# Reordering of the last three tiles on the tensor, scalar and vector engines

A Trainium2 kernel in raw Bass, reviewed for correctness before it was run.

## The reference

~~~python
import numpy as np
import jax
import jax.numpy as jnp
def _softmax(x, axis=-1):
    return jax.nn.softmax(x, axis=axis)
def _gelu(x):
    return jax.nn.gelu(x, approximate=True)
def _silu(x):
    return jax.nn.silu(x)
def _sigmoid(x):
    return jax.nn.sigmoid(x)
def _layernorm(x, axis=-1, eps=1e-05):
    m = jnp.mean(x, axis=axis, keepdims=True)
    v = jnp.var(x, axis=axis, keepdims=True)
    return (x - m) / jnp.sqrt(v + eps)
def _scatter_add(tgt, idx, src, axis=0):
    return tgt.at[idx].add(src)
def _segment_sum(src, seg, n):
    return jax.ops.segment_sum(src, seg, n)
kernel_name = 'mk_flamingo_gated_d1_seqx_r2_99710b'
def setup_inputs(seed: int=0):
    np.random.seed(seed)
    _w = jnp.asarray
    def _rec_inputs():
        import jax
        import jax.numpy as jnp
        _rk = jax.random.key(seed)
        x = -0.000125 + 0.9999 * jax.random.normal(jax.random.fold_in(_rk, 1), (4, 2048, 512), jnp.float32)
        _lenS = 2048 - jax.random.randint(jax.random.fold_in(_rk, 7), (4,), 0, max(1, 2048 // 4) + 1, jnp.int32)
        _lenS2 = 77 - jax.random.randint(jax.random.fold_in(_rk, 8), (4,), 0, max(1, 77 // 4) + 1, jnp.int32)
        _ctx_1024P = jax.random.normal(jax.random.fold_in(_rk, 11), (4, 16, 512), jnp.float32)
        _ctx_1024c = jax.random.dirichlet(jax.random.fold_in(_rk, 511), 0.3 * jnp.ones((16,), jnp.float32), (4, 77))
        _ctx_1024t = jnp.einsum('bsk,bkd->bsd', _ctx_1024c, _ctx_1024P)
        _ctx_1024t = _ctx_1024t * jax.lax.rsqrt(jnp.mean(jnp.square(_ctx_1024t)) + 1e-12) * 0.953939
        ctx_1024 = 4.13588e-05 + 0.999923 * (_ctx_1024t + 0.3 * jax.random.normal(jax.random.fold_in(_rk, 611), (4, 77, 512), jnp.float32))
        _g = jax.random.normal(jax.random.fold_in(_rk, 9001), (2, 1), jnp.float32)
        _g = jnp.sign(_g) * jnp.maximum(jnp.abs(_g), 1.0) + (_g == 0) * 1.0
        g_xattn = _g[0]
        g_ffn = _g[1]
        return (x, ctx_1024, g_xattn, g_ffn)
    x, ctx_1024, g_xattn, g_ffn = _rec_inputs()
    def _L0_xattn_setup():
        import jax, jax.numpy as jnp
        import numpy as np
        key = jax.random.key(seed)
        k1, k2 = jax.random.split(key)
        hidden_states = jax.random.normal(k1, (8, 2048, 512), dtype=jnp.float32)
        visual_hidden_state = jax.random.normal(k2, (8, 512, 512), dtype=jnp.float32)
        return {'hidden_states': hidden_states, 'visual_hidden_state': visual_hidden_state}
    _L0_xattn_all = _L0_xattn_setup()
    _L0_xattn_in = {k: v for k, v in _L0_xattn_all.items() if k in ()}
    del _L0_xattn_all
    def _L0_ffn_setup():
        import jax, jax.numpy as jnp
        import numpy as np
        ALPHA = 1.0
        key = jax.random.key(seed)
        ks = jax.random.split(key, 7)
        B, S, IN, OUT = (8, 4096, 512, 512)
        RANK, DDIM, UDIM = (4, 100, 50)
        return {'hidden_states': jax.random.normal(ks[0], (B, S, IN), dtype=jnp.float32), 'W': jax.random.normal(ks[1], (OUT, IN), dtype=jnp.float32) * 0.02, 'b': jax.random.normal(ks[2], (OUT,), dtype=jnp.float32) * 0.02, 'lora_down': jax.random.normal(ks[3], (RANK, DDIM), dtype=jnp.float32) * 0.1, 'lora_up': jax.random.normal(ks[4], (UDIM, RANK), dtype=jnp.float32) * 0.1, 'down_aux': jax.random.normal(ks[5], (DDIM, IN), dtype=jnp.float32) * 0.03, 'up_aux': jax.random.normal(ks[6], (OUT, UDIM), dtype=jnp.float32) * 0.03}
    _L0_ffn_all = _L0_ffn_setup()
    _L0_ffn_in = {k: v for k, v in _L0_ffn_all.items() if k in ('W', 'b', 'lora_down', 'lora_up', 'down_aux', 'up_aux')}
    del _L0_ffn_all
    return {'x': x, 'ctx_1024': ctx_1024, 'g_xattn': g_xattn, 'g_ffn': g_ffn, 'L0_ffn_W': _L0_ffn_in['W'], 'L0_ffn_b': _L0_ffn_in['b'], 'L0_ffn_lora_down': _L0_ffn_in['lora_down'], 'L0_ffn_lora_up': _L0_ffn_in['lora_up'], 'L0_ffn_down_aux': _L0_ffn_in['down_aux'], 'L0_ffn_up_aux': _L0_ffn_in['up_aux']}
def reference(x, ctx_1024, g_xattn, g_ffn, L0_ffn_W, L0_ffn_b, L0_ffn_lora_down, L0_ffn_lora_up, L0_ffn_down_aux, L0_ffn_up_aux):
    import jax
    import jax.numpy as jnp
    def _L0_xattn_ref(hidden_states, visual_hidden_state):
        import jax, jax.numpy as jnp
        import numpy as np
        fusion_scores = jnp.einsum('bsd,bvd->bsv', hidden_states, visual_hidden_state)
        fusion_probs = jax.nn.softmax(fusion_scores, axis=-1)
        fusion_output = jnp.einsum('bsv,bvd->bsd', fusion_probs, visual_hidden_state)
        return fusion_output
    def _L0_ffn_ref(hidden_states, W, b, lora_down, lora_up, down_aux, up_aux):
        import jax, jax.numpy as jnp
        import numpy as np
        ALPHA = 1.0
        lilora_weight = up_aux @ (lora_up @ (lora_down @ down_aux))
        base = jnp.einsum('bsi,oi->bso', hidden_states, W) + b
        delta = jnp.einsum('bsi,oi->bso', hidden_states, lilora_weight)
        return base + ALPHA * delta
    x = x + jnp.tanh(g_xattn[0]) * _L0_xattn_ref(_layernorm(x, axis=-1), ctx_1024)
    x = x + jnp.tanh(g_ffn[0]) * _L0_ffn_ref(_layernorm(x, axis=-1), L0_ffn_W, L0_ffn_b, L0_ffn_lora_down, L0_ffn_lora_up, L0_ffn_down_aux, L0_ffn_up_aux)
    return x
_drawn_inputs = setup_inputs
def setup_inputs(seed=0):
    import zlib
    import numpy as np
    out = dict(_drawn_inputs(seed))
    spreads = {}
    factors = {'L0_ffn_b': 4.324,
     'L0_ffn_lora_down': 3.111,
     'L0_ffn_lora_up': 3.38,
     'L0_ffn_down_aux': 3.202,
     'L0_ffn_up_aux': 3.347}
    for name, (base, spread) in spreads.items():
        noise = np.random.default_rng([zlib.crc32(name.encode()), seed]).standard_normal(out[name].shape)
        drawn = base * np.exp(spread * noise) if base else spread * noise
        out[name] = jnp.asarray(drawn.astype(out[name].dtype))
    for name, factor in factors.items():
        out[name] = (out[name] * factor).astype(out[name].dtype)
    return out
~~~

## The kernel before

This version passed the check below.

Parts that the change does not touch are left out, as marked.

~~~python
from contextlib import ExitStack
import concourse.bass as bass
from concourse import mybir
F32 = mybir.dt.float32
F32R = mybir.dt.float32r
ALU = mybir.AluOpType
ACT = mybir.ActivationFunctionType
AX = mybir.AxisListType
P = 128
EPS = 1e-5
XRING = 8
UNIT = 2
ORING = 4
TRING = 4
YRING = 3
def build_kernel(nc, x, xt_in, ctx_in, W, b, low_in, low_out, out):
    B, S, D = x.shape
    V = ctx_in.shape[1]
    LR = low_in.shape[1] - D
    U = low_out.shape[0]
    LQ = 32
    KC = D // P
    TB = S // P
    T = B * TB
    HB = XRING
    STATS, ROWS, CENTRE, TURN, PRODUCT, TAKE, SWITCH = HB, HB + 1, HB + 2, HB + 3, HB + 4, HB + 5, 2 * HB - 1
    H = D // 2
    VP = V + 1
    Q = P // 2
    R = VP - Q
    K0 = 96 + R
    DMAS = 5
    FIRST = DMAS + 1
    TAIL = 48
    PACK = (VP, V + TAIL, 2 * V - TAIL)
    BY = 16
# ... lines 37 to 39 left out
    with ExitStack() as stack:
        def sb(name, shape, dt=F32):
            return stack.enter_context(nc.sbuf_tensor(name, shape, dt))
        def ps(name, shape, dt=F32):
            return stack.enter_context(nc.psum_tensor(name, shape, dt))
        def sem(name):
            return stack.enter_context(nc.semaphore(name))
# ... lines 47 to 177 left out
        def _(sp):
# ... lines 179 to 260 left out
            NU = TB // UNIT
# ... lines 262 to 286 left out
                sp.wait_ge(out_ready, T + h)
                sp.dma_start(out_units[T // UNIT - 1][:, 1, h * H:(h + 1) * H],
                             o_sb[:, (T - 1) % ORING, h * H:(h + 1) * H]).then_inc(st_o[-1], 16)
            for i, s in enumerate(st_o):
                sp.wait_ge(s, 16 * (T // ORING) + (32 if i == len(st_o) - 1 else 0))
        @block.gpsimd
        def _(pool):
            pool.memset(ident[:, :], 0.0).then_inc(ident_ok, 1)
            pool.memset(half_neg[:, :], -0.5).then_inc(ident_ok, 1)
            pool.memset(eps[:, :], EPS).then_inc(ident_ok, 1)
            pool.wait_ge(ident_ok, 3)
            pool.affine_select(out=ident[:, :], in_=ident[:, :], compare_op=ALU.not_equal, fill=1.0,
                               base=0, pattern=[[-1, P]], channel_multiplier=1).then_inc(ident_ok, 1)
            pool.memset(c_rows[0:1, :], 0.0).then_inc(row0_ok, 1)
            pool.memset(stacks[:, :, 0, :].bitcast(F32), 0.0).then_inc(zeroed, 1)
            pool.memset(wc[:, :, :, D + V:D + VP].bitcast(F32), 0.0).then_inc(zeroed, 1)
            def x_lo(t, k):
                if t == 0:
                    pool.wait_ge(x0_hi, 1)
                else:
                    pool.wait_ge(xh_ready, t)
                pool.tensor_tensor(xT[:, k % TRING, 1, :, :], xt_raw[:, k % XRING // UNIT, k % UNIT, :, :],
                                   xT[:, k % TRING, 0, :, :].bitcast(F32), ALU.subtract).then_inc(xl_ready, 1)
            def step(t, k):
                if t == T - 3:
                    x_lo(t + 2, k + 2)
                if real(t - 1) and real(t):
                    j, q = (k - 1) % 2, (k - 1) % 4
                    if first(t - 1, 1):
                        pool.wait_ge(biasg_ok, 1)
                    pool.wait_ge(x1_ready, t)
                    if not first(t, 5):
                        pool.wait_ge(out_ready, t - 4)
                    pool.tensor_tensor(x1_bias[:, q, :], x1[:, j, :], bias_g[:, :], ALU.add).then_inc(x1b_ready, 1)
                if not real(t):
                    if real(t + 2):
                        x_lo(t + 2, k + 2)
                q, a, b = (k + 2) % 4, 0 if real(t + 2) else 1, 2 if real(t - 1) else 1
                if real(t - 1):
                    pool.wait_ge(var1_ready, t)
                if real(t + 2):
                    pool.wait_ge(mv_ready, t + 3)
                pool.tensor_tensor(stat_eps[:, q, a:b], stat[:, q, 1 + a:1 + b], eps[:, a:b], ALU.add).then_inc(rs_own, 1)
                pool.wait_ge(rs_own, t + 3)
                pool.tensor_tensor(rs[:, q, a:b], stat_eps[:, q, a:b], half_neg[:, a:b], ALU.pow).then_inc(rs_ready, 1)
                if real(t) and t < T - 3:
                    x_lo(t + 2, k + 2)
            def prep(n, k):
                pass
            xt_landed(pool, 0, 0)
            pool.tensor_copy(xT[:, 0, 0, :, :], xt_raw[:, 0, 0, :, :]).then_inc(x0_hi, 1)
            for k in (-2, -1):
                step(k, k)
            pool.wait_ge(ld_b, 16)
            pool.tensor_scalar(bias_g[:, :], b_row[:, 0:D], tg[:, 1:2], None, ALU.mult).then_inc(biasg_ok, 1)
            all_tiles(step, prep)
        @block.scalar
        def _(act):
            act.dma_start(c_rows[1:VP, :], ctx_in[0]).then_inc(ld_ctx, 16)
            act.dma_start(low_out_sb[:, :], low_out).then_inc(ld_out, 16)
            load_w(act, 1)
            act.dma_start(xt_raw[:, 0, 0, :, :].rearrange("p c r -> p (c r)"), xt_in[0, :, 0:D]).then_inc(ld_first_xt, 16)
            def ctx_rows_hi(n):
                act.wait_ge(ld_ctx, 32 * n + 16)
                if n == 0:
                    act.wait_ge(row0_ok, 1)
                    act.wait_ge(tg_ok, 1)
                else:
                    act.wait_ge(stacked[(n - 1) % 2], stack_landed(n - 1))
                if n == 2:
                    act.wait_ge(stacked[0], 16 * (FIRST + 3))
                act.activation(v_hi[0:PACK[n], 0:D], c_rows[0:PACK[n], :], ACT.Copy, scale=tg[0:PACK[n], 0:1]).then_inc(v_hi_ok, 1)
            def ctx_product_hi(n):
                act.wait_ge(cw_mm, n + 1)
                act.activation(v_hi[0:PACK[n], D:2 * D], cw_ps(n), ACT.Copy, scale=tg[0:PACK[n], 0:1]).then_inc(v_hi_ok, 1)
            def prep(n, k):
                if k == TURN:
                    act.wait_ge(c_tr, n + 1)
                    act.activation(ct_part(n, 0), ct_ps(n), ACT.Copy).then_inc(ct_hi_ok, 1)
            def ctx_columns(n):
                act.wait_ge(s_ready, TB * n)
                act.wait_ge(ct_lo_ok, min(n, 2) + 1)
                for part in range(2):
                    if n == 2:
                        act.activation(wc[:, :, part, D:D + TAIL], ct[:, 1, part, :, V:V + TAIL].bitcast(F32), ACT.Copy)\
                            .then_inc(c_cols, 1)
                        act.activation(wc[:, :, part, D + TAIL:D + V], ct[:, 0, part, :, 0:V - TAIL].bitcast(F32), ACT.Copy)\
                            .then_inc(c_cols, 1)
                    else:
                        at = 0 if n == 1 else V - TAIL
                        act.activation(wc[:, :, part, D:D + V], ct[:, n % 2 if n == 1 else 0, part, :, at:at + V].bitcast(F32),
                                       ACT.Copy).then_inc(c_cols, 1)
            def x_hi(t, k):
                xt_landed(act, t, k)
                if not first(t, TRING):
                    act.wait_ge(x_done, t - TRING + 1)
                act.activation(xT[:, k % TRING, 0, :, :], xt_raw[:, k % XRING // UNIT, k % UNIT, :, :], ACT.Copy)\
                    .then_inc(xh_ready, 1)
            def p_hi(t, k):
                act.wait_ge(pt_ready, t + 1)
                act.activation(pT[0:96, k % 2, 0, :], p_transposed(k)[0:96, :], ACT.Copy).then_inc(pT_hi, 1)
                act.activation(pT[Q:P, k % 2, 1, :], p_transposed(k)[0:Q, :], ACT.Copy).then_inc(pT_hi, 1)
            def exponents(t, k):
                j = k % 2
                act.wait_ge(nmax_ready, t + 1)
                if first(t, 1):
                    act.wait_ge(expd_ok, 1)
                act.activation(expd[:, j, 0:V], scores(k), ACT.Exp, bias=neg_max[:, j:j + 1],
                               scale=rs[:, k % 4, 0:1], accum_out=e_sum[:, j:j + 1]).then_inc(exp_done, 1)
            def probabilities(t, k):
                j = k % 2
                act.wait_ge(inv_ready, t + 1)
                act.activation(p_ext[:, j, 1:1 + 2 * V].rearrange("p (a v) -> p a v", a=2), twice(k), ACT.Copy,
                               scale=e_inv[:, j:j + 1]).then_inc(p_ready, 1)
            def variance(t, k):
                s = (k + 3) % 4
                act.wait_ge(nmean_ready, t + 1)
                act.activation(squares[:, k % 2, :], x1[:, k % 2, :], ACT.Square, bias=x1_nmean[:, k % 2:k % 2 + 1],
                               scale=D ** -0.5, accum_out=stat[:, s, 2:3]).then_inc(var1_ready, 1)
            def first_product_hi():
                act.wait_ge(cw_mm, 1)
                act.wait_ge(zeroed, 1)
                act.wait_ge(row_gate_ok, 1)
                act.activation(stacks[0:VP, 0, 0, D:2 * D], cw_ps(0), ACT.Copy, scale=tg_row[0:VP, 0:1]).then_inc(first_hi, 1)
            def first_product_copies():
                act.wait_ge(first_hi, 1)
                act.activation(stacks[0:Q, 0, 1, D:2 * D], stacks[0:Q, 0, 0, D:2 * D].bitcast(F32), ACT.Copy)\
                    .then_inc(first_hi, 1)
                act.activation(stacks[96:K0, 0, 0, D:2 * D], stacks[Q:VP, 0, 0, D:2 * D].bitcast(F32), ACT.Copy)\
                    .then_inc(first_hi, 1)
            def step(t, k):
                if real(t - 1):
                    p_hi(t - 1, k - 1)
                if t == T - 3:
                    x_hi(t + 2, k + 2)
                if switches(t, SWITCH):
                    ctx_columns(t // TB + 1)
                exponents(t, k)
                if t == 0:
                    first_product_hi()
                probabilities(t, k)
                if t == 0:
                    first_product_copies()
                if t < T - 3:
                    x_hi(t + 2, k + 2)
                if real(t - 1):
                    variance(t - 1, k - 1)
                if packs(t, STATS):
                    ctx_rows_hi(t // TB + 1)
                if packs(t, TAKE):
                    ctx_product_hi(t // TB + 1)
            def last_tiles():
                p_hi(T - 3, T - 3)
                exponents(T - 2, T - 2)
                probabilities(T - 2, T - 2)
                exponents(T - 1, T - 1)
                p_hi(T - 2, T - 2)
                probabilities(T - 1, T - 1)
                variance(T - 3, T - 3)
                p_hi(T - 1, T - 1)
                variance(T - 2, T - 2)
                variance(T - 1, T - 1)
            act.wait_ge(low_mm, 1)
            act.activation(dn_st[:, :], a_ps[0:LR, :], ACT.Copy).then_inc(dn_hi_ok, 1)
            act.wait_ge(low_mm, 2)
            act.activation(up_st[:, :], up_bank(), ACT.Copy).then_inc(up_hi_ok, 1)
            prep(0, TURN)
            act.wait_ge(ct_hi_ok, 1)
            act.activation(wc[:, :, 0, D:D + V], ct_part(0, 0)[:, :, 1:VP].bitcast(F32), ACT.Copy).then_inc(c_cols, 1)
            act.wait_ge(ld_w[0], 16)
            act.activation(tg[:, :], w_all[:, 0:2], ACT.Tanh).then_inc(tg_ok, 1)
            act.wait_ge(tg_ok, 1)
            act.activation(tg_row[:, :], tg[:, 0:1], ACT.Copy).then_inc(row_gate, 1)
            for c in range(KC):
                act.wait_ge(w_tr, c + 1)
                act.activation(wc[:, c, 0, 0:D], w_bank(c), ACT.Copy, scale=tg[:, 1:2]).then_inc(w_hi_ok, 1)
            ctx_rows_hi(0)
            x_hi(1, 1)
            all_tiles(step, prep, T - 2)
            last_tiles()
        @block.tensor
        def _(pe):
            def stay_busy(count):
                for _ in range(count):
                    pe.matmul(y_ps[:, 0, 1, 0:P], ident[:, :], ident[:, :], start=True, stop=True)
            pe.wait_ge(ident_ok, 4)
            stay_busy(8)
            pe.wait_ge(ld_in, 16)
            pe.matmul(a_ps[0:LR, :], low_in_sb[:, 0:LR], low_in_sb[:, LR:LR + D], start=True, stop=True)\
                .then_inc(low_mm, 1)
            def prep(n, k):
                if k == TURN:
                    pe.wait_ge(c_centred, n + 1)
                    if n:
                        pe.wait_ge(v_lo_ok, 2 * n)
                    for c in range(KC):
                        mm = pe.transpose(ct_ps(n)[:, c, :], c_cent[0:PACK[n], c * P:(c + 1) * P], ident[0:PACK[n], 0:PACK[n]])
                    mm.then_inc(c_tr, 1)
                if k == PRODUCT:
                    pe.wait_ge(ct_hi_ok, n + 1)
                    pe.wait_ge(ct_lo_ok, n + 1)
                    m = 0
                    for c in range(KC):
                        for lhs, rhs in ((0, 0), (0, 1), (1, 0)):
                            mm = pe.matmul(cw_ps(n), ct_part(n, lhs)[:, c, :], wc[:, c, rhs, 0:D],
                                           start=(m == 0), stop=(m == 3 * KC - 1))
                            m += 1
                    mm.then_inc(cw_mm, 1)
            def x_product(t, k, h, chunks):
                n = H if h == 0 else H + VP
                for c in chunks:
                    for part, w in ((0, 0), (0, 1), (1, 0)):
                        mm = pe.matmul(y_half(k, h)[:, 0:n], xT[:, k % TRING, part, c, :], wc[:, c, w, h * H:h * H + n],
                                       start=(c == 0 and part == 0 and w == 0),
                                       stop=(c == KC - 1 and part == 1), skip_group_check=True)
                if chunks[-1] == KC - 1:
                    mm.then_inc(s_ready if h == 1 else x_done, 1)
            def cw_part(c, lhs, rhs):
                return pe.matmul(cw_ps(0), ct_part(0, lhs)[:, c, :], wc[:, c, rhs, 0:D], start=(c == 0 and lhs == 0 and rhs == 0),
                                 stop=(c == KC - 1 and rhs == 1), skip_group_check=True)
            def score_part(c, part, w):
                return pe.matmul(y_half(0, 1)[:, 0:H + VP], xT[:, 0, part, c, :], wc[:, c, w, H:H + H + VP],
                                 start=(c == 0 and part == 0 and w == 0), stop=(c == KC - 1 and part == 1), skip_group_check=True)
            def first_scores():
                pe.wait_ge(x0_hi, 1)
                pe.wait_ge(c_cols, 2)
                pe.wait_ge(ct_lo_ok, 1)
                for c in range(KC):
                    pe.wait_ge(w_hi_ok, c + 1)
                    score_part(c, 0, 0)
                    cw_part(c, 0, 0)
                    cw_part(c, 1, 0)
                for c in range(KC):
                    pe.wait_ge(w_lo_ok, c + 1)
                    score_part(c, 0, 1)
                pe.wait_ge(xl_ready, 1)
                for c in range(KC):
                    mm = score_part(c, 1, 0)
                mm.then_inc(s_ready, 1)
                for c in range(KC):
                    mm = cw_part(c, 0, 1)
                mm.then_inc(cw_mm, 1)
            def p_transpose(t, k):
                if t == T - 1:
                    pe.wait_ge(last_mean, 1)
                pe.wait_ge(p_ready, min(2 * t + 2, 2 * T - 1))
                pe.matmul(p_transposed(k)[0:96, :], p_ext[:, k % 2, 0:96], ident[:, :],
                          is_transpose=True, start=(t == T - 2), stop=True, skip_group_check=True).then_inc(pt_ready, 1)
            def p_rows(t, k):
                pe.wait_ge(pT_hi, 2 * t + 2)
                pe.wait_ge(pT_lo, 2 * t + 2)
                pair = t // TB % 2
                if k % TB == 0:
                    pe.wait_ge(stacked[pair], stack_landed(t // TB))
                    if t == 0:
                        pe.wait_ge(first_hi, 3)
                        pe.wait_ge(first_lo, 1)
                if not first(t, 1) and t < T - 1:
                    pe.wait_ge(x1_ready, t)
                rows = (K0, P)
                for s in range(2):
                    mm = pe.matmul(a_bank(k), pT[0:rows[s], k % 2, s, :], stacks[0:rows[s], pair, s, 0:D],
                                   start=(s == 0), stop=(s == 1))
                mm.then_inc(a_ready, 1)
            def p_products(t, k):
                pair = t // TB % 2
                rows = (K0, P)
                for h in (1, 0):
                    for s in range(2):
                        mm = pe.matmul(y_half(k, h)[:, 0:H], pT[0:rows[s], k % 2, s, :],
                                       stacks[0:rows[s], pair, s, D + h * H:D + (h + 1) * H],
                                       start=False, stop=(s == 1), skip_group_check=True)
                mm.then_inc(y_ready, 1)
            def step(t, k):
                if t == 0:
                    first_scores()
                else:
                    pe.wait_ge(xl_ready, t + 1)
                    if not first(t, YRING):
                        pe.wait_ge(out_ready, t - YRING + 1)
                    if k % TB == 0:
                        pe.wait_ge(c_cols, columns_done(t // TB))
                    x_product(t, k, 1, range(0, 1))
                if real(t - 1):
                    p_transpose(t - 1, k - 1)
                if t:
                    x_product(t, k, 1, range(1, KC))
                x_product(t, k, 0, range(0, KC // 2))
                if real(t - 1):
                    p_rows(t - 1, k - 1)
                    p_products(t - 1, k - 1)
                x_product(t, k, 0, range(KC // 2, KC))
            def last_three():
                z, a, b = T - 3, T - 2, T - 1
                pe.wait_ge(xl_ready, a + 1)
                pe.wait_ge(out_ready, a - YRING + 1)
                x_product(a, a, 1, range(0, 1))
                p_transpose(z, z)
                x_product(a, a, 1, range(1, KC))
                pe.wait_ge(xl_ready, b + 1)
                pe.wait_ge(v_hi_ok, 5)
                pe.wait_ge(v_lo_ok, 6)
                x_product(b, b, 1, range(0, KC))
                p_rows(z, z)
                pe.wait_ge(out_ready, b - YRING + 1)
                p_transpose(a, a)
                p_products(z, z)
                x_product(a, a, 0, range(0, KC - 1))
                p_rows(a, a)
                p_transpose(b, b)
                x_product(a, a, 0, range(KC - 1, KC))
                p_products(a, a)
                x_product(b, b, 0, range(0, 1))
                p_rows(b, b)
                x_product(b, b, 0, range(1, KC))
                p_products(b, b)
            def w_transposes(c):
                pe.wait_ge(ld_w[c], 16)
                for o in range(KC):
                    pe.matmul(w_bank(c)[:, o * P:(o + 1) * P], w_part[:, c, o, :], ident[:, :],
                              is_transpose=True, start=(o == 0), stop=False, skip_group_check=True)
            def low_rank(c):
                pe.matmul(w_bank(c), dn_st[:, c * P:(c + 1) * P], up_st[:, :], start=False, stop=True,
                          skip_group_check=True).then_inc(w_tr, 1)
            pe.wait_ge(ld_out, 16)
            pe.matmul(up_bank(), low_out_sb[:, 0:LR], low_out_sb[:, LR:LR + D], start=True, stop=True)\
                .then_inc(low_mm, 1)
            prep(0, TURN)
            w_transposes(0)
            w_transposes(2)
            pe.wait_ge(dn_ok, 1)
            pe.wait_ge(up_ok, 1)
            low_rank(0)
            w_transposes(1)
            low_rank(1)
            low_rank(2)
            w_transposes(3)
            low_rank(3)
            all_tiles(step, prep, T - 2)
            last_three()
        @block.vector
        def _(dve):
            dve.memset(expd[:, :, :], 0.0).then_inc(expd_ok, 1)
            def ctx_rows_lo(n):
                dve.wait_ge(c_own, 2 * n + 1)
                dve.wait_ge(v_hi_ok, 2 * n if n else 1)
                m = PACK[n]
                dve.scalar_tensor_tensor(out=v_lo[0:m, 0:D], in0=c_rows[0:m, :], scalar=tg[0:m, 0:1],
                                         in1=v_hi[0:m, 0:D].bitcast(F32), op0=ALU.mult, op1=ALU.subtract)\
                    .then_inc(v_lo_ok, 1)
            def ctx_mean(n):
                dve.bn_aggr(c_mv[0:PACK[n], :], c_bn[0:PACK[n], :]).then_inc(c_own, 1)
            def prep(n, k):
                if k == STATS:
                    dve.wait_ge(ld_ctx, 32 * n + 16)
                    if n == 0:
                        dve.wait_ge(row0_ok, 1)
                    dve.bn_stats(c_bn[0:PACK[n], :], c_rows[0:PACK[n], :]).then_inc(c_own, 1)
                if k == ROWS:
                    ctx_rows_lo(n)
                    ctx_mean(n)
                if k == CENTRE:
                    dve.wait_ge(c_own, 2 * n + 2)
                    if n == 0:
                        dve.wait_ge(ident_ok, 4)
                        dve.tensor_scalar(c_cent[0:VP, :], c_rows[0:VP, :], c_mv[0:VP, 0:1], ident[0:VP, 0:1],
                                          ALU.subtract, ALU.add).then_inc(c_centred, 1)
                    else:
                        dve.tensor_scalar(c_cent[0:PACK[n], :], c_rows[0:PACK[n], :], c_mv[0:PACK[n], 0:1], None, ALU.subtract)\
                            .then_inc(c_centred, 1)
                if k == TURN:
                    dve.wait_ge(ct_hi_ok, n + 1)
                    dve.tensor_tensor(ct_part(n, 1), ct_ps(n), ct_part(n, 0).bitcast(F32), ALU.subtract)\
                        .then_inc(ct_lo_ok, 1)
                if k == TAKE:
                    dve.wait_ge(v_hi_ok, 2 * n + 1)
                    m = PACK[n]
                    dve.scalar_tensor_tensor(out=v_lo[0:m, D:2 * D], in0=cw_ps(n), scalar=tg[0:m, 0:1],
                                             in1=v_hi[0:m, D:2 * D].bitcast(F32), op0=ALU.mult, op1=ALU.subtract)\
                        .then_inc(v_lo_ok, 1)
            def row_stats(t, k):
                x_landed(dve, t, k)
                dve.bn_stats(bn[:, k % 2, :], x_sb[:, k % XRING, :]).then_inc(bn_ok, 1)
                dve.wait_ge(bn_ok, t + 1)
                dve.bn_aggr(stat[:, k % 4, 0:2], bn[:, k % 2, :]).then_inc(mv_ready, 1)
            def maxima(t, k):
                j = k % 2
                dve.wait_ge(s_ready, t + 1)
                dve.reduce_max(s_max[:, j:j + 1], scores(k), AX.X).then_inc(max_own, 1)
                dve.wait_ge(max_own, t + 1)
                dve.wait_ge(rs_ready, t + 1)
                dve.tensor_scalar(neg_max[:, j:j + 1], s_max[:, j:j + 1], rs[:, k % 4, 0:1], -1.0,
                                  ALU.mult, ALU.mult).then_inc(nmax_ready, 1)
                if not first(t, 2):
                    dve.wait_ge(pt_ready, t - 1)
                dve.tensor_scalar(p_ext[:, j, 0:1], stat[:, k % 4, 0:1], -1.0, None, ALU.mult)\
                    .then_inc(last_mean if t == T - 1 else p_ready, 1)
            def x1_rows(t, k):
                j = k % 2
                dve.wait_ge(a_ready, t + 1)
                if not first(t, 2):
                    dve.wait_ge(var1_ready, t - 1)
                    dve.wait_ge(x1b_ready, t - 1)
                dve.scalar_tensor_tensor(out=x1[:, j, :], in0=a_bank(k), scalar=1.0, in1=x_sb[:, k % XRING, :],
                                         op0=ALU.mult, op1=ALU.add, accum_out=x1_sum[:, j:j + 1])\
                    .then_inc(x1_ready, 1)
            def x1_mean(t, k):
                j = k % 2
                dve.wait_ge(x1_ready, t + 1)
                dve.tensor_scalar(x1_nmean[:, j:j + 1], x1_sum[:, j:j + 1], -D ** -1.5, None, ALU.mult)\
                    .then_inc(nmean_ready, 1)
            def inverse(t, k):
                j = k % 2
                dve.wait_ge(exp_done, t + 1)
                dve.reciprocal(e_inv[:, j:j + 1], e_sum[:, j:j + 1]).then_inc(inv_ready, 1)
            def p_lo(t, k):
                j, r = k % 2, p_transposed(k)
                dve.wait_ge(pT_hi, 2 * t + 1)
                dve.tensor_tensor(pT[96:K0, j, 0, :], r[Q:VP, :], pT[Q:VP, j, 0, :].bitcast(F32), ALU.subtract)\
                    .then_inc(pT_lo, 1)
                dve.wait_ge(pT_hi, 2 * t + 2)
                dve.tensor_tensor(pT[0:Q, j, 1, :], r[0:Q, :], pT[0:Q, j, 0, :].bitcast(F32), ALU.subtract)\
                    .then_inc(pT_lo, 1)
            def output(t, k):
                q = k % 4
                dve.wait_ge(y_ready, t + 1)
                dve.wait_ge(rs_ready, t + 4)
                if t == T - 1:
                    dve.wait_ge(last_x1b_ready, 1)
                else:
                    dve.wait_ge(x1b_ready, t + 1)
                if not first(t, ORING):
                    dve.wait_ge(st_o[q // UNIT], 16 * unit_turn(t, k, ORING))
                if t == T - 1:
                    for h in range(2):
                        cols = slice(h * H, (h + 1) * H)
                        dve.scalar_tensor_tensor(out=o_sb[:, q, cols], in0=y_half(k, h)[:, 0:H], scalar=rs[:, (k + 3) % 4, 1:2],
                                                 in1=x1_bias[:, q, cols], op0=ALU.mult, op1=ALU.add).then_inc(out_ready, 1)
                else:
                    dve.scalar_tensor_tensor(out=o_sb[:, q, :].rearrange("p (h d) -> p h d", h=2), in0=y_both(k),
                                             scalar=rs[:, (k + 3) % 4, 1:2],
                                             in1=x1_bias[:, q, :].rearrange("p (h d) -> p h d", h=2),
                                             op0=ALU.mult, op1=ALU.add).then_inc(out_ready, 1)
            def first_product_lo():
                dve.wait_ge(first_hi, 1)
                dve.scalar_tensor_tensor(out=v_lo[Q:VP, D:2 * D], in0=cw_ps(0)[Q:VP, :], scalar=tg_row[Q:VP, 0:1],
                                         in1=stacks[Q:VP, 0, 0, D:2 * D].bitcast(F32), op0=ALU.mult, op1=ALU.subtract)\
                    .then_inc(v_lo_ok, 1)
                dve.scalar_tensor_tensor(out=stacks[Q:P, 0, 1, D:2 * D], in0=cw_ps(0)[0:Q, :], scalar=tg_row[0:Q, 0:1],
                                         in1=stacks[0:Q, 0, 0, D:2 * D].bitcast(F32), op0=ALU.mult, op1=ALU.subtract)\
                    .then_inc(first_lo, 1)
            def step(t, k):
                maxima(t, k)
                if t == 0:
                    row_stats(1, 1)
                if real(t - 2):
                    output(t - 2, k - 2)
                inverse(t, k)
                if t == 0:
                    first_product_lo()
                if real(t - 1):
                    x1_rows(t - 1, k - 1)
                    x1_mean(t - 1, k - 1)
                row_stats(t + 2, k + 2)
                p_lo(t, k)
            def last_x1_bias():
                dve.wait_ge(biasg_ok, 1)
                dve.tensor_tensor(x1_bias[:, (T - 1) % 4, :], x1[:, (T - 1) % 2, :], bias_g[:, :], ALU.add).then_inc(last_x1b_ready, 1)
            def last_tiles():
                maxima(T - 2, T - 2)
                output(T - 4, T - 4)
                inverse(T - 2, T - 2)
                maxima(T - 1, T - 1)
                x1_rows(T - 3, T - 3)
                inverse(T - 1, T - 1)
                x1_mean(T - 3, T - 3)
                p_lo(T - 2, T - 2)
                x1_rows(T - 2, T - 2)
                p_lo(T - 1, T - 1)
                x1_mean(T - 2, T - 2)
                output(T - 3, T - 3)
                x1_rows(T - 1, T - 1)
                x1_mean(T - 1, T - 1)
                dve.wait_ge(x1_ready, T)
                last_x1_bias()
                output(T - 2, T - 2)
                output(T - 1, T - 1)
            prep(0, STATS)
            dve.wait_ge(c_own, 1)
            ctx_mean(0)
            prep(0, CENTRE)
            dve.wait_ge(dn_hi_ok, 1)
            dve.tensor_tensor(dn_st[2 * LQ:LR, :], a_ps[2 * LQ:LR, :], dn_st[2 * LQ:LR, :].bitcast(F32), ALU.subtract)\
                .then_inc(dn_ok, 1)
            dve.wait_ge(up_hi_ok, 1)
            dve.tensor_tensor(up_st[LQ:2 * LQ, :], up_bank()[LQ:2 * LQ, :], up_st[LQ:2 * LQ, :].bitcast(F32),
                              ALU.subtract).then_inc(up_ok, 1)
            prep(0, TURN)
            dve.tensor_tensor(wc[:, :, 1, D:D + V], ct_ps(0)[:, :, 1:VP], ct_part(0, 0)[:, :, 1:VP].bitcast(F32), ALU.subtract)\
                .then_inc(c_cols, 1)
            dve.wait_ge(row_gate, 1)
            dve.memset(tg_row[0:1, :], 1.0).then_inc(row_gate_ok, 1)
            for c in range(KC):
                dve.wait_ge(w_hi_ok, c + 1)
                dve.scalar_tensor_tensor(out=wc[:, c, 1, 0:D], in0=w_bank(c), scalar=tg[:, 1:2],
                                         in1=wc[:, c, 0, 0:D].bitcast(F32), op0=ALU.mult, op1=ALU.subtract)\
                    .then_inc(w_lo_ok, 1)
                if c == 2:
                    row_stats(0, 0)
            ctx_rows_lo(0)
            all_tiles(step, prep, T - 2)
            last_tiles()
def kernel(x, ctx_1024, g_xattn, g_ffn, L0_ffn_W, L0_ffn_b, L0_ffn_lora_down, L0_ffn_lora_up,
           L0_ffn_down_aux, L0_ffn_up_aux):
    import numpy as np
    import concourse.bacc as bacc
    from concourse.bass_utils import run_bass_kernel_spmd
    nc = bacc.Bacc("TRN2", target_bir_lowering=False, num_devices=1)
    def thrice(a):
        wide = np.zeros((a.shape[0], 64 + a.shape[1]), a.dtype)
        for q in range(3):
            wide[:, 32 * q:32 * q + a.shape[1]] = a
        return wide
    b, n, d = x.shape
    xt = np.reshape(x, (b * n // (UNIT * 128), 128, UNIT, d // 128, 128))
    xt = np.reshape(np.transpose(xt, (0, 4, 2, 3, 1)), (b * n // (UNIT * 128), 128, UNIT * d))
    gates = np.broadcast_to(np.concatenate([g_xattn, g_ffn]), (128, 2))
    rows = np.reshape(L0_ffn_W, (d // 128, 128, d // 128, 128))
    rows = np.reshape(np.transpose(rows, (1, 2, 0, 3)), (128, d * d // 128))
    ins = {
        "x": x, "xt": xt, "ctx": ctx_1024, "w": np.concatenate([gates, rows], axis=1),
        "b": L0_ffn_b,
        "low_in": np.concatenate([thrice(np.transpose(L0_ffn_lora_down)), L0_ffn_down_aux], axis=1),
        "low_out": np.concatenate([thrice(L0_ffn_lora_up), np.transpose(L0_ffn_up_aux)], axis=1),
    }
    arrays, args = {}, []
    for name, a in ins.items():
        arrays[f"in_{name}"] = np.ascontiguousarray(a)
        args.append(nc.dram_tensor(f"in_{name}", arrays[f"in_{name}"].shape, mybir.dt.from_np(arrays[f"in_{name}"].dtype),
                                   kind="ExternalInput").ap())
    out = nc.dram_tensor("out", x.shape, F32, kind="ExternalOutput").ap()
    build_kernel(nc, *args, out)
    r = run_bass_kernel_spmd(nc, [arrays], core_ids=[0])
    return r.results[0]["out"]
~~~

## The change

The change shortens the tail of the pipeline, where the last three tiles run without a following step to hide their latencies. The second half of tile T-3's `h=0` product is held back so that the tensor engine has work while later softmax rows are prepared. `p_hi(T-2)` moves ahead of the last exponent, and the vector engine takes `maxima` and `inverse` earlier, with `p_lo` placed between them. The arithmetic and the semaphore totals stay the same; only the order within each engine's stream changes.

~~~diff
--- before.py
+++ after.py
@@ -438,10 +438,10 @@
             def last_tiles():
                 p_hi(T - 3, T - 3)
                 exponents(T - 2, T - 2)
                 probabilities(T - 2, T - 2)
+                p_hi(T - 2, T - 2)
                 exponents(T - 1, T - 1)
-                p_hi(T - 2, T - 2)
                 probabilities(T - 1, T - 1)
                 variance(T - 3, T - 3)
                 p_hi(T - 1, T - 1)
                 variance(T - 2, T - 2)
@@ -574,9 +574,10 @@
                 x_product(t, k, 0, range(0, KC // 2))
                 if real(t - 1):
                     p_rows(t - 1, k - 1)
                     p_products(t - 1, k - 1)
-                x_product(t, k, 0, range(KC // 2, KC))
+                if t < T - 3:
+                    x_product(t, k, 0, range(KC // 2, KC))
             def last_three():
                 z, a, b = T - 3, T - 2, T - 1
                 pe.wait_ge(xl_ready, a + 1)
                 pe.wait_ge(out_ready, a - YRING + 1)
@@ -586,20 +587,21 @@
                 pe.wait_ge(xl_ready, b + 1)
                 pe.wait_ge(v_hi_ok, 5)
                 pe.wait_ge(v_lo_ok, 6)
                 x_product(b, b, 1, range(0, KC))
-                p_rows(z, z)
+                x_product(z, z, 0, range(KC // 2, KC))
                 pe.wait_ge(out_ready, b - YRING + 1)
                 p_transpose(a, a)
+                p_rows(z, z)
                 p_products(z, z)
-                x_product(a, a, 0, range(0, KC - 1))
+                x_product(a, a, 0, range(0, 1))
                 p_rows(a, a)
+                x_product(a, a, 0, range(1, 2))
                 p_transpose(b, b)
-                x_product(a, a, 0, range(KC - 1, KC))
+                x_product(a, a, 0, range(2, KC))
                 p_products(a, a)
-                x_product(b, b, 0, range(0, 1))
                 p_rows(b, b)
-                x_product(b, b, 0, range(1, KC))
+                x_product(b, b, 0, range(0, KC))
                 p_products(b, b)
             def w_transposes(c):
                 pe.wait_ge(ld_w[c], 16)
                 for o in range(KC):
@@ -747,21 +749,23 @@
                 if real(t - 1):
                     x1_rows(t - 1, k - 1)
                     x1_mean(t - 1, k - 1)
                 row_stats(t + 2, k + 2)
-                p_lo(t, k)
+                if t < T - 3:
+                    p_lo(t, k)
             def last_x1_bias():
                 dve.wait_ge(biasg_ok, 1)
                 dve.tensor_tensor(x1_bias[:, (T - 1) % 4, :], x1[:, (T - 1) % 2, :], bias_g[:, :], ALU.add).then_inc(last_x1b_ready, 1)
             def last_tiles():
                 maxima(T - 2, T - 2)
+                p_lo(T - 3, T - 3)
+                inverse(T - 2, T - 2)
                 output(T - 4, T - 4)
-                inverse(T - 2, T - 2)
                 maxima(T - 1, T - 1)
+                p_lo(T - 2, T - 2)
+                inverse(T - 1, T - 1)
                 x1_rows(T - 3, T - 3)
-                inverse(T - 1, T - 1)
                 x1_mean(T - 3, T - 3)
-                p_lo(T - 2, T - 2)
                 x1_rows(T - 2, T - 2)
                 p_lo(T - 1, T - 1)
                 x1_mean(T - 2, T - 2)
                 output(T - 3, T - 3)
~~~

## The check

The check is the build for the chip, then a run in the instruction-level simulator with its race detector on. The run must end, and the outputs must be finite and agree with the reference within bounds. The ways it can end:

A. it passes
B. a data race: two accesses to the same memory (SBUF, PSUM or DRAM) that nothing orders, a PSUM bank conflict among them
C. a semaphore race: a wait that different increments can meet, or an increment or clear that is not ordered with a wait and can change what the wait sees
D. deadlock or hang: instructions wait on each other for ever, whether the build finds the cycle, the simulator stops, or the run times out
E. NaN or inf turns up in an output or on the way
F. wrong values: finite, but they differ from the reference by more than the check allows
G. a read of memory that was never written or still holds another tile's data, or an access out of bounds
H. the build refuses the kernel: no space, an operand or instruction that the hardware rules do not allow, or a check of the builder such as low-precision accumulation
I. the chip stops the program with an error

## The review, before the run

With T = 64, the tail tiles are z = 61, a = 62 and b = 63.

**Deadlock.** Walking the new streams together:
- `p_transpose(61)` waits `p_ready` ≥ 124, which ACT and DVE step 61 supply. ACT then runs `p_hi(61)`.
- DVE `maxima(62)` needs `s_ready` 63, which comes after that transpose on PE. `p_lo(61)`, `inverse(62)` and `output(60)` follow. `output(60)` needs `y_ready` 61 and `rs_ready` 64, and both come from step 61.
- PE's wait for `out_ready` 61 is then met. `p_transpose(62)` needs `p_ready` 126.
- `p_hi(62)` precedes `exponents(63)` on ACT, and `maxima(63)` precedes `p_lo(62)` on DVE, so there is no cycle.
- `p_rows(62)` waits `x1_ready` 62 from `x1_rows(61)`, which needs `p_rows(61)`.
- `p_transpose(63)` has `last_mean` and `p_ready` 127. Pool steps 62 to 64 receive `var1_ready` 62 to 64.

**Semaphore ambiguity.** `p_ready` has two producers. `maxima(62)` now comes before `p_lo(61)`, so its increment might seem able to stand in for `probabilities(61)`. It cannot: `maxima(62)` waits `s_ready` 63, which PE posts after `p_transpose(61)` has passed its wait. `pT_hi`, `pT_lo`, `x_done` and `s_ready` each have one producer here, still in tile order. `x_done` 62 comes late, but `x_hi(63)` needs only 60.

**SBUF reuse.**
- `pT` slot 0: `p_hi(62)` follows `p_transpose(62)`, which comes after `p_products(60)` on PE.
- `pT` slot 1: `p_transpose(63)` follows `p_products(61)`.
- `p_ext`, `e_inv`, `neg_max`, `x1` and `x1_nmean` keep their waits. `xT` slot 1 has no later writer.

**Accumulation.** `x_product(z, z, 0, range(KC // 2, KC))` carries no `start`, and nothing restarts that bank in between, so the sum continues correctly.

**PSUM banks.** This is the place of least trust. `p_transposed` is in the omitted lines, so its bank must be inferred.
- `y_ps` has six banks and `a_ps` is a full row. `x_product(b, b, 1, ...)` runs before `out_ready` 61 and after the `v_hi_ok`/`v_lo_ok` waits. `y_half(63, 1)` is therefore in the context bank, and `y_ps` slot 0, half 1 is spare.
- `start=(t == T - 2)`, placed after the `out_ready` 61 wait, says the transpose of 62 uses that spare bank.
- Such a move is needed if ordinary transposes sit in the unused columns of `y_half(k, 0)`. In ordinary steps that bank has already been started and finished. For tile 62 its product comes after the transpose.
- Unused columns of `y_half(k, 1)` would need no special `start`. Those of `y_half(k + 1, 1)` would have PE writing the bank while ACT reads it at every step.

The code clearly guards banks by quadrant. The second subtraction of `p_lo` waits `pT_hi` 2t+2, though its data needs only the first copy. That wait keeps DVE off partitions 0–63 while ACT reads them. The Trainium skill's PSUM page says that two engines on one bank and quadrant collide even at disjoint columns.

Before the change, all of `x_product(61, 61, 0, ...)` preceded `p_transpose(61)`. Now its last two chunks follow it, with only `xl_ready`, `v_hi_ok` and `v_lo_ok` waits in between. They write columns 0:256 of `y_half(61, 0)` on all partitions. Meanwhile `p_hi(61)` and `p_lo(61)` may read the transpose in that same bank. The waits on `pT_hi` and `pT_lo` 124 are in `p_rows(z, z)`, which now comes later still.

The 21 intervening matmuls may usually give the readers time, but no semaphore orders the pair. Moving `p_lo(61)` behind `maxima(62)` narrows that margin. If the transpose is in another bank, this objection falls away.

The other banks are safe. `p_transpose(63)` follows `p_rows(62)`, which waits for both readers of 62. `a_ps` keeps its `x1_ready` waits. Slot 0 is guarded by `out_ready` 61.

**Numerics, shapes, build.** Operands and shapes are unchanged, and no new operand form appears.

Chances: A 0.32, B 0.58, C 0.02, D 0.03, E 0.01, F 0.02, G 0.01, H 0.01, I 0.00.

Forecast: B

## The result

The version failed with a data race.

~~~text
PsumBankConflict: PSUM bank conflict (core 0): PE WRITE(y_ps) and the earlier Activation READ(y_ps) both use PSUM bank 2, partitions 0-31, and nothing orders them: the earlier instruction is Activation instruction #404 and engine PE is only synchronized with Activation instructions through #401. Two engines may not access one 2048-byte PSUM bank within the same 32-partition quadrant at the same time, reads included and whether or not their bytes overlap (here partitions 0-63 on Activation and 0-127 on PE): the bank is one single-ported RAM per partition and the hardware does not arbitrate. On trn2 the NEFF runs to completion and NRT reports TRAINIUM_NC_ERROR_TYPE_PSUM_COLLISION (NRT_EXEC_COMPLETED_WITH_ERR, code 1004), a colliding read can return corrupted data and a colliding Activation or DVE write is mostly dropped; measured for every pairing of a PE write, an Activation read or write and a DVE read or write in one block, clean across quadrants and across banks. Order the two with a semaphore wait, or put them on different banks. (neuron-cc's scheduler fences such pairs, in a pass concourse does not run; Tile serializes the accesses to each PSUM bank.)
Prior Instruction I-1732 : ACT Activation out=[dt.float32r@pT_set+33152:[[512, 64], [1, 128]]] in=[dt.float32@y_ps_set+1280:[[3072, 64], [1, 128]], 0, 1, 0] func=ActivationFunctionType.Copy  update:S[pT_hi]++1
Current Instruction I-4175 :  PE Matmult out=[dt.float32@y_ps_set+1024:[[3072, 128], [1, 256]]] in=[dt.float32r@wc_set+2360:[[4720, 128], [1, 256]], dt.float32r@xT_set+1280:[[4096, 128], [1, 128]]] start_tensor_calc=False stop_tensor_calc=False tile_size=(128, 128) tile_position=(0, 0) 
~~~

## The repair

A later version passed the same check. Against the failing version:

~~~diff
--- before.py
+++ after.py
@@ -582,18 +582,20 @@
                 pe.wait_ge(xl_ready, a + 1)
                 pe.wait_ge(out_ready, a - YRING + 1)
                 x_product(a, a, 1, range(0, 1))
                 p_transpose(z, z)
                 x_product(a, a, 1, range(1, KC))
                 pe.wait_ge(xl_ready, b + 1)
                 pe.wait_ge(v_hi_ok, 5)
                 pe.wait_ge(v_lo_ok, 6)
                 x_product(b, b, 1, range(0, KC))
+                pe.wait_ge(pT_hi, 2 * z + 2)
+                pe.wait_ge(pT_lo, 2 * z + 2)
                 x_product(z, z, 0, range(KC // 2, KC))
                 pe.wait_ge(out_ready, b - YRING + 1)
                 p_transpose(a, a)
                 p_rows(z, z)
                 p_products(z, z)
                 x_product(a, a, 0, range(0, 1))
                 p_rows(a, a)
                 x_product(a, a, 0, range(1, 2))
                 p_transpose(b, b)
~~~

## Why

The fault is that PE writes a PSUM bank while ACT may still be reading a transpose from it. Two edits on PE cause it. The new guard `if t < T - 3:` removes the last two chunks of tile 61's `h=0` product from the ordinary step. The line `x_product(z, z, 0, range(KC // 2, KC))` puts them back in `last_three`, after `p_transpose(z, z)`.

**The bank.** The helpers are in the lines left out, but the message gives the offsets.
- A row of `y_ps` has 3072 elements, which is six banks of 512.
- ACT reads at +1280, which is bank 2, columns 256 to 383, partitions 0 to 63.
- PE writes at +1024, which is bank 2, columns 0 to 255, all partitions.
- The bytes are disjoint but the bank and the quadrants are shared.

**The instructions.**
- The write takes `xT` at 1280 = 1024 + 256, which is ring slot 1, part 0, chunk 2. It takes `wc` at 2360 = 2 × 1180, which is chunk 2, part 0, column 0. Tile 61 has 61 % 4 = 1, so this fits the first matmul of the moved line.
- The read writes `pT` at 33152 = 64 × 512 + 384, which is partition 64, slot 1, part 1. That is the second copy of `p_hi` for an odd tile.
- Tile 61 is odd, and it is the tile that PE has just transposed. So `p_transposed(61)` lies in unused columns of `y_half(61, 0)`.

**The missing order.** ACT runs `probabilities(61)`, `variance(60)` and then the two copies of `p_hi(61)`. The message numbers the second copy #404; if waits are not numbered, `probabilities(61)` is #401. That is the last ACT instruction PE has synchronised with, through the `p_ready` wait of 124 in `p_transpose`.

Between that transpose and the moved product PE waits only for `xl_ready`, `v_hi_ok` and `v_lo_ok`, none of which covers `p_hi(61)`. The covering waits, `pT_hi` and `pT_lo` at 124, are in `p_rows(z, z)`, which comes later.

Before the change the same chunks ran in step 61, ahead of the transpose on PE. In an ordinary step the next writes to that bank come after `p_rows`.

**The repair.** It adds two lines before the moved product:
- `pe.wait_ge(pT_hi, 2 * z + 2)` waits for 124, which is both ACT copies of tile 61. This removes the reported pair.
- `pe.wait_ge(pT_lo, 2 * z + 2)` waits for both subtractions of `p_lo(61)`, which read the same transpose from DVE and were just as unordered. The message does not report that pair.

Each counter has one producer engine, in tile order, so 124 cannot be reached early. The waits cannot close a cycle. `p_transpose(z, z)` releases `p_hi(61)`. The `s_ready` that `maxima(62)` needs before `p_lo(61)` is posted by `x_product(a, a, 1, range(1, KC))`. Both stand before the new waits on PE.

This is a real order, so it cures the fault. The like waits in `p_rows(z, z)` are now already met. By the code, the `pT_lo` wait alone would imply the other, because `p_lo` waits for `pT_hi` 124 before its last subtraction (not run).

The reorderings on ACT and DVE stay in the repaired version and are not the cause. The evidence does not settle which bank holds the transposes of tiles 62 and 63, beyond the repaired version passing.

## On a chip

It could do harm on a chip. The Trainium skill's PSUM page reports that a PE write against an ACT read in one bank and quadrant raises the collision error even at disjoint columns, and that colliding reads mostly get wrong data. Nothing shown tells whether the two would overlap in time here, with 21 matmuls of the two `h=1` products issued between the transpose and the write.

## The review in hindsight

The review was right in letter and in place. The deciding step was: "Before the change, all of `x_product(61, 61, 0, ...)` preceded `p_transpose(61)`. Now its last two chunks follow it, with only `xl_ready`, `v_hi_ok` and `v_lo_ok` waits in between." It then found the covering waits in `p_rows(z, z)`, which PE reaches after the moved product.

It inferred the bank of `p_transposed` from the `start=(t == T - 2)` flag and from which order of work would be safe. The offset 1280 in the message confirms that inference for tile 61. It also treated disjoint columns as no protection.

Its placing of the transpose of tile 62 in the spare bank is neither confirmed nor refuted by the message.

## What to carry to other kernels

When a matmul is moved past another instruction on the same engine, list the other engines' reads and writes of every PSUM bank it writes, and find the wait that orders each of them with it in the new place. A wait inside a later helper call protects nothing issued earlier. Count by bank and quadrant rather than by columns: scratch placed in the unused columns of an accumulator bank ties every write of that accumulator in a shared quadrant to the scratch's readers.
